# A change to a kernel

A Trainium2 kernel in raw Bass. Each change is traced through the code before it is run; then its result is given, and at the end why.

## The inputs

From the reference program:

~~~python
kernel_name = 'mk_seq_postln_d2_jaxref_r8_7fea7b'
~~~

The reference program's inputs, by name, type and shape:

~~~text
L0_attn_x: float32 [8, 256, 256]
L0_attn_in_proj_w: float32 [768, 256]
L0_attn_in_proj_b: float32 [768]
L0_attn_short_w: float32 [768, 1, 3]
L0_attn_short_b: float32 [768]
L0_attn_mlp_w0: float32 [64, 3]
L0_attn_mlp_b0: float32 [64]
L0_attn_sin_freq: float32 [1, 64]
L0_attn_mlp_w1: float32 [64, 64]
L0_attn_mlp_b1: float32 [64]
L0_attn_mlp_w2: float32 [64, 64]
L0_attn_mlp_b2: float32 [64]
L0_attn_mlp_w3: float32 [256, 64]
L0_attn_filter_bias: float32 [256]
L0_attn_out_proj_w: float32 [256, 256]
L0_attn_out_proj_b: float32 [256]
L0_ffn_W1: float32 [1024, 256]
L0_ffn_W2: float32 [256, 1024]
L0_ffn_W3: float32 [1024, 256]
L1_attn_Wq: float32 [256, 256]
L1_attn_Wk: float32 [256, 64]
L1_attn_Wv: float32 [256, 64]
L1_attn_Wo: float32 [256, 256]
L1_ffn_w_gate: float32 [256, 64]
L1_ffn_w_shared_up: float32 [256, 128]
L1_ffn_w_shared_down: float32 [64, 256]
L1_ffn_w_up: float32 [64, 256, 64]
L1_ffn_w_down: float32 [64, 32, 256]
~~~

## The kernel

This version passes the check below. Parts that the changes do not touch are left out, as marked.

~~~python
from contextlib import ExitStack
import concourse.bass as bass
from concourse import mybir
F32 = mybir.dt.float32
F32R = mybir.dt.float32r
BF16 = mybir.dt.bfloat16
ALU = mybir.AluOpType
ACT = mybir.ActivationFunctionType
AX_X = mybir.AxisListType.X
P = 128
NB, L, D = 8, 256, 256
TOK = NB * L
LT = L // P
DT = D // P
CH = 3 * D // P
FO = 64
HID = 1024
HT = HID // P
# ... lines 19 to 21 left out
E, EH, HS = 64, 32, 64
# ... lines 23 to 33 left out
def mixed_kernel(nc, x, xT, w_in, b_in, short_w, short_b, mlp_w0, mlp_b0, freq, mlp_w1, mlp_b1, mlp_w2, mlp_b2,
                 mlp_w3, filter_bias, w_out, b_out, w1, w3, w2, wqv, wo, wgate, ws_up, ws_down,
                 we_gate, we_val, we_down, mats, decay, pos_emb, expert_sel, out):
    with ExitStack() as ctx:
        def sb(name, shape, dt=F32):
            return ctx.enter_context(nc.sbuf_tensor(name, shape, dt))
# ... lines 40 to 64 left out
        def views(store, *shapes):
            got, at_word = [], 0
            for shape in shapes:
# ... lines 68 to 70 left out
                piece = store[:, at_word:at_word + n]
                dims = " ".join("abc"[:len(shape)])
                if len(shape) > 1:
                    piece = piece.rearrange(f"p ({dims}) -> p {dims}", **dict(zip("abc", shape)))
                got.append(piece)
# ... lines 76 to 79 left out
        win, u, uc, vT, vtok, Vr, Vi, Yr, pr0 = views(
            store_a, (DT, 3 * D), (CH, L + 2), (CH, L), (DT, L), (LT, D), (LT, D), (LT, D), (LT, D), (LT, D))
        store_b = sb("store_b", [P, 2 * DT * HID + HT * D])
        w1_sb, w3_sb, w2_sb = views(store_b, (DT, HID), (DT, HID), (HT, D))
# ... lines 84 to 86 left out
        w2_tmp, _ = views(store_c, (HT, D), (HT, D))
        prob = views(store_c, (HKV, 2 * L), (HKV, 2 * L))
        hT2, = views(store_c, (ET, L))
        xtok = sb("xtok", [P, NB * LT, D])
# ... lines 91 to 101 left out
        lnA, lnA_in = sb("lnA", [P, LT, D]), sb("lnA_in", [P, LT, D])
        x1T = sb("x1T", [P, DT, L])
        th = sb("th", [P, 2, L])
        hT = sb("hT", [P, HT, L])
        lnB, lnB_in = sb("lnB", [P, LT, D]), sb("lnB_in", [P, LT, D])
        decay_sb, taps = lnB, lnB_in
# ... lines 108 to 119 left out
        lnC, lnC_in = sb("lnC", [P, LT, D]), sb("lnC_in", [P, LT, D])
# ... lines 121 to 126 left out
        tsum = sb("tsum", [P, LT])
        picked = sb("picked", [P, LT, E], BF16)
        before = sb("before", [P, E], BF16)
# ... lines 130 to 138 stand in the diff
        bank = [ps[:, n, :] for n in range(8)]
        s_mat, s_filt, s_wa, s_x, s_xT, s_wb, s_w2l, s_wc, s_wd = (sem("s_" + n) for n in (
            "mat", "filt", "wa", "x", "xT", "wb", "w2l", "wc", "wd"))
# ... lines 142 to 146 left out
        i_ready = sem("i_ready")
        i_bias2 = sem("i_bias2")
        i_pads = sem("i_pads")
# ... lines 150 to 157 stand in the diff
            def __init__(self, eng, s, per=None):
                self.eng, self.s, self.per, self.n = eng, s, per, 0
            def begin(self, b):
                if self.n and self.per is None:
                    self.per = self.n
                self.b, self.n = b, 0
# ... lines 164 to 166 left out
            def settle(self):
                self.eng.wait_ge(self.s, self.n if self.per is None else self.b * self.per + self.n)
        def at(eng, name, b, k, per):
            eng.wait_ge(S[name], b * per + k)
        def ago(eng, name, b, k, per):
            if not (isinstance(b, int) and b == 0):
                eng.wait_ge(S[name], (b - 1) * per + k)
        def hold():
            nc.vector.memset(scratch[:, :], 0.0)
        def tiles(b):
            return bass.ds(b * LT, LT)
        def toks(b):
# ... lines 179 to 194 stand in the diff
            turn(3, 2, 1, 0)
            with eng.Fori(4, NB) as i:
                turn(i, i - 1, i - 2, i - 3)
            turn(None, NB - 1, NB - 2, NB - 3)
            turn(None, None, NB - 1, NB - 2)
            turn(None, None, None, NB - 1)
# ... lines 201 to 205 left out
        def each_batch(eng, step):
            step(0)
            with eng.Fori(1, NB) as b:
                step(b)
        block = ctx.enter_context(nc.Block())
        @block.sync
        def _(sp):
# ... lines 213 to 218 left out
            sp.dma_start(w2_sb[:, :, :], w2).then_inc(s_w2l, 16)
# ... lines 220 to 225 left out
            at(sp, "a_full", NB - 1, 9, 9)
            for dst, src in ((weg, we_gate), (wev, we_val)):
                sp.dma_start(dst, src).then_inc(s_wd, 16)
            at(sp, "b_full", NB - 1, 9, 10)
            for dst, src in ((esel, expert_sel), (wed, we_down)):
                sp.dma_start(dst, src).then_inc(s_wd, 16)
            with sp.Fori(0, NB) as b:
                at(sp, "d_ln", b, 2, 2)
                sp.dma_start(out[:, tiles(b), :], lnD[:, :, :]).then_inc(s_out, 16)
            sp.wait_ge(s_out, 16 * NB)
        @block.scalar
        def _(act):
# ... lines 238 to 246 left out
            def a_u(b, part):
                at(act, "a_full", b, part + 1, 9)
                ago(act, "a_yx" if part == 2 else "a_vT", b, 1, 1)
                for q in range(2):
                    m = 4 - 2 * part + q
                    nc.scalar.activation(u[:, m, 2:L + 2], halves(bank[0])[:, q, :], ACT.Identity,
                                         bias=bin_sb[:, m:m + 1])
                    last = nc.scalar.activation(uc[:, m, :], halves(bank[0])[:, q, :], ACT.Identity,
                                                bias=bias2[:, m:m + 1], scale=sw[:, 2, m:m + 1])
                last.then_inc(S["a_u"], 1)
            def a_vtok(b):
                at(act, "a_full", b, 4, 9)
                nc.scalar.activation(vtok[:, :, :], halves(bank[0]), ACT.Copy).then_inc(S["a_vtok"], 1)
            def a_spec(b, k):
                at(act, "a_full", b, 5 + k, 9)
                ago(act, "a_Yr", b, 1, 1)
                ago(act, "a_Yi", b, 1, 1)
                nc.scalar.activation((Vr, Vi)[k][:, :, :], halves(bank[0]), ACT.Copy)\
                    .then_inc(S[("a_Vr", "a_Vi")[k]], 1)
            def a_x1T(b):
                at(act, "a_full", b, 9, 9)
                ago(act, "b_full", b, 8, 10)
                nc.scalar.activation(x1T[:, :, :], halves(bank[0]), ACT.Copy).then_inc(S["a_x1T"], 1)
            def b_th(b, h):
                at(act, "b_full", b, h + 1, 10)
                if h >= 2:
                    at(act, "b_g", b, h - 1, 8)
                else:
                    ago(act, "b_g", b, h + 7, 8)
                nc.scalar.activation(th[:, h % 2, :], bank[1 + h % 2][:, 0:L], ACT.Tanh, scale=0.5)\
                    .then_inc(S["b_th"], 1)
            def b_x2T(b):
                at(act, "b_full", b, 10, 10)
                ago(act, "c_qv", b, 1, 1)
                nc.scalar.activation(x2T[:, :, :], halves(bank[2]), ACT.Copy).then_inc(S["b_x2T"], 1)
            def c_sq(b):
                at(act, "c_qv", b, 1, 1)
                ago(act, "c_ssum", b, 1, 1)
                for t in range(LT):
                    last = nc.scalar.activation(sq[:, t, :], bank[3 + t][:, 0:QV], ACT.Square, scale=DH ** -0.5)
                last.then_inc(S["c_sq"], 1)
                ago(act, "c_pv", b, 4, 4)
# ... lines 289 to 293 left out
                last.then_inc(S["c_v"], 1)
            def c_qtc(b):
                at(act, "c_qt", b, 1, 1)
                ago(act, "c_s", b, 4, 4)
                for h in range(HKV):
                    nc.scalar.activation(QT[:, h, :, :], halves(bank[3 + h]), ACT.Copy)
                for odd in range(2):
                    for r in (slice(0, 64), slice(64, 128)):
                        last = nc.scalar.activation(KT[r, odd::2, :], halves(bank[7])[64 * odd:64 * odd + 64], ACT.Copy)
                last.then_inc(S["c_qtc"], 1)
            def c_exp(b, n):
                at(act, "c_s", b, n + 1, 4)
                if n >= 2:
                    at(act, "c_pv", b, n - 1, 4)
                else:
                    ago(act, "c_pv", b, n + 3, 4)
                for h in range(0, HKV, 2):
                    last = nc.scalar.activation(prob[n % 2][:, h:h + 2, :], ps[:, 3 + h:5 + h, :], ACT.Exp)
                last.then_inc(S["c_p"], 1)
            def c_ss(b):
                at(act, "c_wo", b, 1, 1)
                at(act, "c_ms", b, 1, 1)
                for t in range(LT):
                    last = nc.scalar.activation(sq[:, t, 0:D], halves(bank[5])[:, t, :], ACT.Square,
                                                scale=D ** -0.5)
                last.then_inc(S["c_ss"], 1)
            def c_x3(b):
                at(act, "c_tr", b, 1, 1)
                nc.scalar.activation(x3s[:, :, :], halves(bank[5]), ACT.Copy)
                nc.scalar.activation(x3T[:, :, toks(b)], halves(bank[5]), ACT.Copy).then_inc(S["c_x3"], 1)
            def c_sc(b):
                at(act, "c_lg", b, 1, 1)
                ago(act, "c_pick", b, 1, 1)
                nc.scalar.activation(rep[:, :, :], bank[6][:, 0:LT * E].rearrange("p (t e) -> p t e", t=LT),
                                     ACT.Tanh, scale=0.5).then_inc(S["c_sc"], 1)
# ... lines 329 to 341 stand in the diff
                    at(act, "d_full", b, j + 1, ET + 1)
                    used(act, "d_g", b, j)
                    n = P if j < ET else HS
# ... lines 345 to 348 left out
        def _(pe):
            mm, tr = nc.tensor.matmul, nc.tensor.transpose
# ... lines 351 to 353 left out
            mm(bank[0][0:FO, 0:L], m0[:, :], pos_sb[:, :], start=True, stop=True).then_inc(i_pe, 1)
            pe.wait_ge(i_act, 1)
            mm(bank[0][0:FO, 0:L], m1[:, :], hf[:, :], start=True, stop=True).then_inc(i_pe, 1)
            pe.wait_ge(i_act, 2)
            mm(bank[0][0:FO, 0:L], m2[:, :], hf[:, :], start=True, stop=True).then_inc(i_pe, 1)
            pe.wait_ge(i_act, 3)
            for t in range(LT):
                last = mm(halves(bank[0])[:, t, :], hf[:, t * P:(t + 1) * P], m3[:, :], start=True, stop=True)
            last.then_inc(i_pe, 1)
            pe.wait_ge(i_dve, 20)
            for k, (first, wide) in enumerate((("cos_t", "cos_w"), ("msin_t", "msin_w"))):
                view = halves(bank[1 + k])
                mm(view[:, 0, :], mat[first][:, :], taps[:, 0, :], start=True, stop=True)
                mm(view[:, 1, :], mat[first][:, :], taps[:, 1, :], start=True, stop=False)
                last = mm(view[:, 1, :], mat[wide][:, :], taps[:, 0, :], start=False, stop=True)
            last.then_inc(i_pe, 1)
            pe.wait_ge(i_w2, 6)
            for q in range(HT // 2):
                mm(bank[4 + q][:, :], mat["had"][:, :], w2_tmp[:, 2 * q:2 * q + 2, :].rearrange("p a d -> p (a d)"),
# ... lines 373 to 376 left out
            def a_u(b, part):
                a_wait(b, part)
                for q in range(2):
                    m = 4 - 2 * part + q
                    for c in range(DT):
                        last = mm(halves(bank[0])[:, q, :], win[:, c, m * P:(m + 1) * P], xT0[:, c, toks(b)],
                                  start=c == 0, stop=c == DT - 1)
                last.then_inc(S["a_full"], 1)
            def a_wait(b, k):
                name, n, per = (("a_x1T", 1, 1), ("a_u", 1, 3), ("a_u", 2, 3), ("a_u", 3, 3), ("a_vtok", 1, 1),
                                ("a_Vr", 1, 1), ("a_Vi", 1, 1), ("a_yx", 1, 1), ("a_free", 1, 1))[k]
                (ago if k == 0 else at)(pe, name, b, n, per)
            def a_vT(b):
                a_wait(b, 3)
                at(pe, "a_vT", b, 1, 1)
                for t in range(LT):
                    for m in range(DT):
                        last = tr(halves(bank[0])[:, t, m * P:(m + 1) * P], vT[:, m, t * P:(t + 1) * P], ident[:, :])
                last.then_inc(S["a_full"], 1)
            def a_dft(b, k):
                a_wait(b, 4 + k)
                at(pe, "a_vtok", b, 1, 1)
                last = mm(bank[0][:, :], mat[("cos_t", "msin_t")[k]][:, :],
                          vtok[:, :, :].rearrange("p t d -> p (t d)"), start=True, stop=True)
                last.then_inc(S["a_full"], 1)
            def a_idft(b):
                a_wait(b, 6)
                at(pe, "a_Yr", b, 1, 1)
                at(pe, "a_Yi", b, 1, 1)
                for m in range(DT):
                    for t in range(LT):
                        o = halves(bank[0])[:, m, t * P:(t + 1) * P]
                        mm(o, Yr[:, t, m * P:(m + 1) * P], mat["icos"][:, :], start=True, stop=False)
                        last = mm(o, Yi[:, t, m * P:(m + 1) * P], mat["imsin"][:, :], start=False, stop=True)
                last.then_inc(S["a_full"], 1)
            def a_out(b):
                a_wait(b, 7)
                at(pe, "a_yx", b, 1, 1)
                for t in range(LT):
                    for m in range(DT):
                        last = mm(halves(bank[0])[:, t, :], yx[:, m, t * P:(t + 1) * P], wout[:, m, :],
                                  start=m == 0, stop=m == DT - 1)
                last.then_inc(S["a_full"], 1)
            def turn_rows(dst, src):
                for m in range(DT):
                    for t in range(LT):
                        last = tr(halves(dst)[:, m, t * P:(t + 1) * P], src[:, t, m * P:(m + 1) * P], ident[:, :])
                return last
            def a_tr(b):
                a_wait(b, 8)
                at(pe, "a_ln", b, 2, 2)
                turn_rows(bank[0], lnA).then_inc(S["a_full"], 1)
            def b_up(b, h):
                if h == 0:
                    at(pe, "a_x1T", b, 1, 1)
                if h >= 2:
                    at(pe, "b_h", b, h - 1, 8)
                elif h == 0:
                    ago(pe, "b_free", b, 1, 1)
                else:
                    ago(pe, "b_x2T", b, 1, 1)
                for q, w in enumerate((w1_sb, w3_sb)):
                    for c in range(DT):
# ... lines 440 to 454 stand in the diff
                turn_rows(bank[2], lnB).then_inc(S["b_full"], 1)
            def c_qv(b):
                at(pe, "b_x2T", b, 1, 1)
                ago(pe, "c_yn", b, 1, 1)
                for t in range(LT):
                    for c in range(DT):
                        last = mm(bank[3 + t][:, 0:QV], x2T[:, c, t * P:(t + 1) * P], wqv_sb[:, c, :],
                                  start=c == 0, stop=c == DT - 1)
                last.then_inc(S["c_qv"], 1)
# ... lines 464 to 470 stand in the diff
                           qpad[:, t, 2 * n:2 * n + 2, :].rearrange("p h s -> p (h s)"), ident[:, :])
                for p in range(2):
                    for t in range(LT):
                        last = tr(halves(bank[7])[:, p, t * P:(t + 1) * P],
                                  kpad[:, t, 2 * p:2 * p + 2, :, :].rearrange("p h s d -> p (h s d)"), ident[:, :])
                last.then_inc(S["c_qt"], 1)
            def c_s(b, n):
                if n == 0:
                    at(pe, "c_qtc", b, 1, 1)
                    at(pe, "c_ql", b, 1, 1)
                else:
                    at(pe, "c_p", b, n, 4)
                odd, t = n // 2, n % 2
                r = slice(64 * odd, 64 * odd + 64)
                for h in range(HKV):
                    last = mm(bank[3 + h][:, :], KT[r, h, t * P:(t + 1) * P],
                              QT[r, h, :, :].rearrange("p g n -> p (g n)"), start=True, stop=True)
                last.then_inc(S["c_s"], 1)
            def c_pv(b, n):
                at(pe, "c_p", b, n + 1, 4)
                if n == 2:
                    at(pe, "c_y", b, 1, 2)
                for h in range(HKV):
                    last = mm(bank[7][32 * h:32 * h + 32, :], vaug[:, n % 2, h, :], prob[n % 2][:, h, :],
                              start=n % 2 == 0, stop=n % 2 == 1, skip_group_check=True)
                last.then_inc(S["c_pv"], 1)
            def c_den(b):
                at(pe, "c_y", b, 2, 2)
                for p in range(2):
                    last = mm(bank[3 + p][:, :], mat["sumsel"][:, :],
                              yT[:, 2 * p:2 * p + 2, :].rearrange("p g n -> p (g n)"), start=True, stop=True)
                last.then_inc(S["c_den"], 1)
            def c_wo(b):
                at(pe, "c_yn", b, 1, 1)
                at(pe, "c_p", b, 4, 4)
                for t in range(LT):
                    for g in range(G):
                        last = mm(halves(bank[5])[:, t, :], yT[:, g, t * P:(t + 1) * P], wo_sb[:, g, :],
# ... lines 509 to 515 stand in the diff
                at(pe, "c_x3", b, 1, 1)
                for t in range(LT):
                    for c in range(DT):
                        last = mm(bank[6][:, t * E:(t + 1) * E], x3s[:, c, t * P:(t + 1) * P], wg_sb[:, c, :],
                                  start=c == 0, stop=c == DT - 1)
                last.then_inc(S["c_lg"], 1)
            def c_pos(b):
                at(pe, "c_pick", b, 1, 1)
                at(pe, "c_y", b, 2, 2)
                ago(pe, "c_before", b, 1, 1)
                if isinstance(b, int) and b == 0:
                    pe.wait_ge(i_pads, 1)
                mm(bank[7][:, 0:E], trib[:, :], picked[:, 0, :], start=True, stop=False)
                mm(bank[7][:, 0:E], onesb[:, :], before[:, :], start=False, stop=True)
                mm(bank[7][:, E:2 * E], trib[:, :], picked[:, 1, :], start=True, stop=False)
                mm(bank[7][:, E:2 * E], onesb[:, :], picked[:, 0, :], start=False, stop=False)
                mm(bank[7][:, E:2 * E], onesb[:, :], before[:, :], start=False, stop=True).then_inc(S["c_pos"], 1)
            def c_wtr(b):
                at(pe, "c_w", b, 1, 1)
                for t in range(LT):
                    last = tr(bank[7][:, t * P:(t + 1) * P], wtok[:, t, :], ident[:, :])
                last.then_inc(S["c_wtr"], 1)
            pe.wait_ge(s_wb, 32)
            pe.wait_ge(s_wc, 48)
            def s_then_pv(n):
                def step(b):
                    if n < 4:
                        c_s(b, n)
# ... lines 544 to 555 stand in the diff
            def down(b, j):
                at(pe, "d_h", b, j + 1, ET + 1)
                if j == 0:
                    ago(pe, "d_accd", b, 1, 1)
                for t in range(LT):
                    h = hT2[:, j, t * P:(t + 1) * P] if j < ET else hs[:, t * P:(t + 1) * P]
                    w = wed[:, j, :] if j < ET else wsd[:, :]
                    last = mm(bank[4 + t][:, 0:D], h, w, start=j == 0, stop=j == ET)
                if j == ET:
                    last.then_inc(S["d_acc"], 1)
            def d_experts(b):
                for j in range(ET + 1):
# ... lines 568 to 571 left out
                    o = halves(bank[2 * (j % 2)])
                    if j < ET:
                        for q, w in enumerate((weg, wev)):
                            for c in range(DT):
                                mm(o[:, q, :], w[:, c, j * P:(j + 1) * P], x3T[:, c, toks(b)],
                                   start=c == 0, stop=c == DT - 1)
                        last = mm(bank[1 + 2 * (j % 2)][:, 0:L], esel[:, j, :], gateT[:, toks(b)],
                                  start=True, stop=True)
                    else:
                        for q in range(2):
                            for c in range(DT):
                                last = mm(o[0:HS, q, :], wsu[:, c, (1 - q) * HS:(2 - q) * HS], x3T[:, c, toks(b)],
# ... lines 584 to 589 left out
        def _(dve):
            V = nc.vector
            setup = Chain(dve, i_dve)
            setup.begin(0)
# ... lines 594 to 609 left out
            setup.link(V.tensor_tensor(taps[:, :, :], halves(bank[0]), decay_sb[:, :, :], ALU.mult))
# ... lines 611 to 613 left out
            setup.link(V.tensor_copy(Kr[:, :, :], halves(bank[1])))
            setup.link(V.tensor_copy(Ki[:, :, :], halves(bank[2])))
# ... lines 616 to 622 left out
            for q in range(HT // 2):
                dve.wait_ge(i_w2pe, q + 1)
                last = V.tensor_copy(w2_sb[:, 2 * q:2 * q + 2, :], halves(bank[4 + q]))
            last.then_inc(i_w2done, 1)
            dve.wait_ge(i_w2done, 1)
            V.memset(scratch[:, :], 0.0).then_inc(i_ready, 1)
            dve.wait_ge(s_x, 16)
# ... lines 630 to 636 stand in the diff
                ch.settle()
                hold()
# ... lines 639 to 644 stand in the diff
                                    ALU.subtract, ALU.mult).then_inc(S[k + "_ln"], 1)
            def a_conv(b, part):
                ch = chains["A"]
                if part == 0:
                    ch.begin(b)
                at(dve, "a_u", b, part + 1, 3)
                for q in range(2):
                    m = 4 - 2 * part + q
                    ch.link(V.scalar_tensor_tensor(out=uc[:, m, :], in0=u[:, m, 1:L + 1], scalar=sw[:, 1, m:m + 1],
                                                   in1=uc[:, m, :], op0=ALU.mult, op1=ALU.add))
                ch.settle()
                for q in range(2):
                    m = 4 - 2 * part + q
                    ins = V.scalar_tensor_tensor(out=uc[:, m, :], in0=u[:, m, 0:L], scalar=sw[:, 0, m:m + 1],
                                                 in1=uc[:, m, :], op0=ALU.mult, op1=ALU.add)
                    if q == 0:
                        ch.link(ins)
                ins.then_inc(S["a_conv"], 1)
                if part == 1:
                    ch.settle()
                    at(dve, "a_conv", b, 2, 3)
                    V.tensor_tensor(vT[:, :, :], uc[:, 4:6, :], uc[:, 2:4, :], ALU.mult).then_inc(S["a_vT"], 1)
            def a_Yr(b):
                ch = chains["A"]
                at(dve, "a_Vr", b, 1, 1)
                at(dve, "a_Vi", b, 1, 1)
                ago(dve, "a_full", b, 7, 9)
# ... lines 672 to 682 left out
                V.tensor_tensor(Yr[:, 1, :], Yr[:, 1, :], pr[1][:, 0, :], ALU.subtract).then_inc(S["a_Yr"], 1)
            def a_yx(b):
                at(dve, "a_full", b, 7, 9)
# ... lines 686 to 698 stand in the diff
                if h == 0:
                    ch.begin(b)
                    ago(dve, "b_full", b, 9, 10)
                at(dve, "b_th", b, h + 1, 8)
                o = halves(bank[1 + h % 2])
                V.scalar_tensor_tensor(out=hT[:, h, :], in0=th[:, h % 2, :], scalar=1.0, in1=o[:, 0, :],
                                       op0=ALU.add, op1=ALU.mult).then_inc(S["b_g"], 1)
                at(dve, "b_g", b, h + 1, 8)
# ... lines 707 to 718 stand in the diff
                ch.begin(b)
                at(dve, "c_sq", b, 1, 1)
# ... lines 721 to 726 stand in the diff
                for t in range(LT):
                    V.tensor_tensor(qpad[:, t, :, :].rearrange("p h (s d) -> p h s d", d=DH),
                                    bank[3 + t][:, 0:HQ * DH].rearrange("p (h d) -> p h d", d=DH).unsqueeze(2)
# ... lines 730 to 740 left out
                V.tensor_tensor(parts[:, :, 1, :].bitcast(F32R), k, parts[:, :, 0, :], ALU.subtract)\
                    .then_inc(S["c_q"], 1)
            def c_ql(b):
                at(dve, "c_qtc", b, 1, 1)
# ... lines 745 to 750 left out
                last.then_inc(S["c_ql"], 1)
            def c_y(b, p):
                at(dve, "c_pv", b, 2 * p + 2, 4)
                if p == 0:
                    ago(dve, "c_wo", b, 1, 1)
                V.tensor_copy(yT[:, 2 * p:2 * p + 2, :], halves(bank[7])).then_inc(S["c_y"], 1)
            def c_yn(b):
                ch = chains["C"]
                at(dve, "c_den", b, 1, 1)
                for p in range(2):
                    ch.link(V.reciprocal(rsum[:, 2 * p:2 * p + 2, :], halves(bank[3 + p])))
# ... lines 762 to 774 stand in the diff
                                                  scalar=rms[:, t:t + 1], in1=xtok[:, bass.ds(b * LT + t, 1), :].rearrange("p o d -> p (o d)"),
                                                  op0=ALU.mult, op1=ALU.add)
                    if t == 0:
                        ch.link(last)
# ... lines 779 to 788 stand in the diff
                ch.settle()
                hold()
                for t in range(LT):
# ... lines 792 to 800 left out
                ago(dve, "c_before", b, 1, 1)
                ago(dve, "c_pos", b, 1, 1)
                V.tensor_tensor(picked[:, :, :], rep[:, :, :], sc[:, :, :], ALU.not_equal).then_inc(S["c_pick"], 1)
                ch.link(V.reciprocal(tsum[:, :], tsum[:, :]))
                at(dve, "c_pick", b, 1, 1)
                ch.link(V.tensor_tensor(sc[:, :, :], sc[:, :, :], picked[:, :, :], ALU.mult))
                ch.settle()
            def c_w(b):
                ch = chains["R"]
                at(dve, "c_pos", b, 1, 1)
                ago(dve, "c_wtr", b, 1, 1)
                pos = bank[7][:, 0:LT * E].rearrange("p (t e) -> p t e", t=LT)
                V_last = V.scalar_tensor_tensor(out=wtok[:, :, 0:E], in0=pos, scalar=float(CAP), in1=sc[:, :, :],
                                                op0=ALU.is_lt, op1=ALU.mult)
                ch.link(V_last)
                ch.settle()
                for t in range(LT):
                    last = V.tensor_scalar(wtok[:, t, 0:E], wtok[:, t, 0:E], tsum[:, t:t + 1], 0.5, ALU.mult, ALU.mult)
# ... lines 819 to 831 stand in the diff
                    n = P if j < ET else HS
                    o = halves(bank[2 * (j % 2)])
                    h = hT2[:, j, :] if j < ET else hs[:, :]
# ... lines 835 to 847 left out
                for t in range(LT):
                    last = V.tensor_tensor(lnC_in[:, t, :], bank[4 + t][:, 0:D],
# ... lines 850 to 852 left out
                for t in range(LT):
                    V.bn_stats(stat["D"][:, t, :], lnC_in[:, t, :]).then_inc(S["d_dve"], 1)
                at(dve, "d_dve", b, ET + LT, ET + LT)
                hold()
                for t in range(LT):
                    last = V.bn_aggr(mv["D"][:, t, :], stat["D"][:, t, :])
# ... lines 859 to 861 left out
                if not (isinstance(b, int) and b == 0):
                    dve.wait_ge(s_out, 16 * b)
                for t in range(LT):
                    V.tensor_scalar(lnD[:, t, :], lnC_in[:, t, :], mv["D"][:, t, 0:1], rstd["D"][:, t:t + 1],
# ... lines 866 to 868 left out
        def _(pool):
# ... lines 870 to 884 left out
            src, dst = w2_sb, w2_tmp
            for n, step in enumerate((1, 2, 4)):
                s = src[:, :, :].rearrange("p (o two i) d -> p o two i d", two=2, i=step)
                d = dst[:, :, :].rearrange("p (o two i) d -> p o two i d", two=2, i=step)
                for o in range(HT // (2 * step)):
# ... lines 890 to 896 left out
            for t in range(NB * LT):
                Gp.tensor_tensor(out=xtok[:, t, :], in0=xtok[:, t, :], in1=bout[:, :], op=ALU.add).then_inc(i_bout, 1)
            pool.wait_ge(i_bout, NB * LT)
            def rstd_of(key, b):
                k = key.lower()
                at(pool, k + "_var", b, 1, 1)
# ... lines 903 to 910 stand in the diff
                k = key.lower()
                at(pool, k + "_ln", b, 2, 2)
                Gp.tensor_copy(xtok[:, tiles(b), :], src[:, :, :]).then_inc(S[k + "_kept"], 1)
            def a_Yi(b):
                at(pool, "a_Vi", b, 1, 1)
                ago(pool, "a_full", b, 7, 9)
# ... lines 917 to 928 left out
                Gp.tensor_tensor(out=Yi[:, 1, :], in0=Yi[:, 1, :], in1=pr[2][:, 0, :], op=ALU.add)\
                    .then_inc(S["a_pool2"], 1)
                at(pool, "a_pool2", b, 4, 4)
# ... lines 932 to 941 stand in the diff
                ago(pool, "c_q", b, 1, 1)
# ... lines 943 to 949 stand in the diff
            def c_rows(b):
                at(pool, "c_ssum", b, 1, 1)
# ... lines 952 to 961 stand in the diff
                    .then_inc(S["c_cnt"], 1)
# ... lines 963 to 973 stand in the diff
                Gp.tensor_tensor(out=rstd["D"][:, :], in0=mv["D"][:, :, 1], in1=ln_eps[:, :], op=ALU.add)\
                    .then_inc(S["d_pool"], 1)
                at(pool, "d_pool", b, 1, 1)
                Gp.tensor_tensor(out=rstd["D"][:, :], in0=rstd["D"][:, :], in1=mhalf[:, 0:LT], op=ALU.pow)\
                    .then_inc(S["d_rstd"], 1)
            each_batch(pool, d_power)
def kernel(**inputs):
# ... lines 981 to 986 left out
    def rows(a):
# ... lines 988 to 991 left out
    up = v["L1_ffn_w_up"].transpose(1, 0, 2)
    x = v["L0_attn_x"].reshape(TOK, D)
    laid = {
        "x": rows(x), "xT": rows(x.T),
        "w_in": rows(v["L0_attn_in_proj_w"].T), "b_in": v["L0_attn_in_proj_b"].reshape(CH, P).T,
# ... lines 997 to 1002 left out
        "w_out": rows(v["L0_attn_out_proj_w"].T), "b_out": np.broadcast_to(v["L0_attn_out_proj_b"], (P, D)),
        "w1": rows(v["L0_ffn_W1"].T), "w3": rows(v["L0_ffn_W3"].T), "w2": rows(v["L0_ffn_W2"].T),
        "wqv": rows(np.concatenate([v["L1_attn_Wq"], v["L1_attn_Wv"]], axis=1)),
        "wo": wo_pad.reshape(P, G, D), "wgate": rows(v["L1_ffn_w_gate"]),
        "ws_up": rows(v["L1_ffn_w_shared_up"]), "ws_down": v["L1_ffn_w_shared_down"],
        "we_gate": rows(up[:, :, :EH].reshape(D, E * EH)), "we_val": rows(up[:, :, EH:].reshape(D, E * EH)),
        "we_down": rows(v["L1_ffn_w_down"].reshape(E * EH, D)),
# ... lines 1010 to 1017 left out
    square = {
# ... lines 1019 to 1024 left out
    pos = np.linspace(0.0, 1.0, L, dtype=np.float32)
    ang = np.float32(0.0001) * (np.float32(2 * math.pi) * np.linspace(0.0, L - 1.0, L, dtype=np.float32) / L)
    deltas = np.abs(np.linspace(math.log(0.01) / 1.5, math.log(0.01) / 0.3, D, dtype=np.float32))
    laid["mats"] = np.stack([square[m] for m in MATS]).astype(np.float32)
    laid["pos_emb"] = np.stack([pos, np.cos(ang), -np.sin(ang)]).astype(np.float32)
    laid["decay"] = rows(np.exp(-pos[:, None] * deltas[None, :]).astype(np.float32))
# ... lines 1031 to 1043 left out
    return r.results[0]["out_0"].reshape(NB, L, D)
~~~

## The check

Each version is built for the chip and then run in the instruction-level simulator with its race detector on. The run must end, and the outputs must be finite and agree with the reference within bounds. A version can fail by a data race, a semaphore race, a deadlock, NaN or inf, wrong values, a read of memory that it has not written, or a refusal by the build. The simulator fills memory that was never written with NaN and refuses most reads of bytes that still belong to an earlier tile. The race detector takes semaphore waits and drains, with what follows from them, as order. Queue order serves between TensorE's matmuls and transposes, except in the row-tile case below; on another engine it does not order a compute instruction's write after an earlier compute instruction's read, whatever the distance. It also counts as data races, when nothing orders them, two engines on one PSUM bank and 32-partition quadrant, reads included; two matmuls from different row tiles of one tiling mode into one bank and quadrant; and two Pool instructions in which different Q7 cores both read or both write the same 16 partitions, the cores being counted from each operand's start partition. A wait on an engine's compute instruction covers its earlier compute instructions. Most reads of SBUF or PSUM bytes last written under another tensor's name are refused, padding included.

## Change 1, to the kernel above

~~~diff
--- before.py
+++ after.py
@@ -130,9 +130,9 @@
         onesb = sb("onesb", [P, P], BF16)
         trib = sb("trib", [P, P], BF16)
         wtok = sb("wtok", [P, LT, P])
-        stat = {k: sb("stat" + k, [P, LT, 6]) for k in "ABCD"}
-        mv = {k: sb("mv" + k, [P, LT, 2]) for k in "ABCD"}
-        rstd = {k: sb("rstd" + k, [P, LT]) for k in "ABCD"}
+        stat = {k: sb("stat" + k, [P, LT, 6]) for k in "ABRD"}
+        mv = {k: sb("mv" + k, [P, LT, 2]) for k in "ABRD"}
+        rstd = {k: sb("rstd" + k, [P, LT]) for k in "ABRD"}
         lnD = lnB
         hs = sb("hs", [HS, L])
         ps = ctx.enter_context(nc.psum_tensor("ps", [P, 8, 512], F32))
@@ -150,8 +150,8 @@
         i_bout = sem("i_bout")
         names = """a_full a_free a_u a_conv a_vT a_vtok a_Vr a_Yr a_Yi a_yx a_ln a_x1T a_dve a_pool a_var a_rstd a_kept a_Vi a_pool2
                    b_full b_free b_th b_g b_h b_ln b_x2T b_dve b_pool b_var b_rstd b_kept
-                   c_qv c_sq c_ms c_rs c_q c_v c_qt c_qtc c_s c_p c_pv c_y c_den c_ssum c_yn c_wo c_ss c_rms c_wod c_ln c_tr c_x3
-                   c_dve c_pool c_var c_rstd c_kept c_lg c_sc c_pick c_pos c_posd c_w c_wtr c_gateT c_before c_cnt c_ql r_dve
+                   c_qv c_sq c_ms c_rs c_q c_v c_qt c_qtc c_s c_p c_pv c_y c_den c_ssum c_yn c_wo c_ss c_rms c_wod c_tr c_x3
+                   c_dve c_pool r_pool r_var r_rstd r_kept r_ln c_lg c_sc c_pick c_pos c_posd c_w c_wtr c_gateT c_before c_cnt c_ql r_dve
                    d_full d_free d_th d_h d_hs d_acc d_accd d_dve d_pool d_var d_rstd d_ln d_act d_g""".split()
         S = {n: sem(n) for n in names}
         class Chain:
@@ -179,16 +179,15 @@
             return bass.ds(b * L, L)
         def halves(t):
             return t.rearrange("p (a n) -> p a n", a=2)
-        ORDER = [("C", 0), ("R", 0), ("B", 0), ("A", 0), ("R", 1), ("B", 1), ("A", 1), ("B", 2), ("R", 2), ("B", 3),
-                 ("R", 3), ("C", 1), ("A", 2), ("B", 4), ("C", 2), ("A", 3), ("C", 3), ("A", 4), ("C", 4), ("A", 5),
-                 ("B", 5), ("C", 5), ("B", 6), ("C", 6), ("B", 7), ("A", 6), ("C", 7), ("B", 8), ("A", 7), ("C", 8),
-                 ("B", 9), ("A", 8)]
+        ORDER = """B.up0 R.ln1 A.u0 C.qv R.ln2 B.up1 R.tr A.u1 B.up2 R.logit B.up3 C.q A.u2 B.up4 C.qt A.vT R.route
+                   B.up5 A.real B.up6 A.imag B.up7 C.s0 B.down0 C.s1 A.back C.s2 A.out A.ln1 C.s3 C.s4 A.ln2 A.tr
+                   C.den B.down1 B.ln1 R.pos C.out C.square B.ln2 B.tr R.weight""".split()
         def layers(eng, steps):
             def turn(a, b, c, r):
-                for piece, k in ORDER:
-                    n = {"A": a, "B": b, "C": c, "R": r}[piece]
-                    if n is not None and steps[piece][k] is not None:
-                        steps[piece][k](n)
+                for step in ORDER:
+                    n = {"A": a, "B": b, "C": c, "R": r}[step[0]]
+                    if n is not None and step in steps:
+                        steps[step](n)
             turn(0, None, None, None)
             turn(1, 0, None, None)
             turn(2, 1, 0, None)
@@ -329,13 +328,12 @@
             def c_gateT(b):
                 at(act, "c_wtr", b, 1, 1)
                 nc.scalar.activation(gateT[:, toks(b)], bank[7][0:E, 0:L], ACT.Copy).then_inc(S["c_gateT"], 1)
-            layers(act, {
-                "A": [lambda b: a_u(b, 0), lambda b: a_u(b, 1), lambda b: a_u(b, 2), a_vtok,
-                      lambda b: a_spec(b, 0), lambda b: a_spec(b, 1), None, None, a_x1T],
-                "B": [lambda b, h=h: b_th(b, h) for h in range(HT)] + [None, b_x2T],
-                "C": [c_sq, c_qtc] + [lambda b, n=n: c_exp(b, n) for n in range(4)]
-                + [None, None, c_ss],
-                "R": [c_x3, c_sc, None, c_gateT]})
+            layers(act, {"A.u0": lambda b: a_u(b, 0), "A.u1": lambda b: a_u(b, 1), "A.u2": lambda b: a_u(b, 2),
+                         "A.vT": a_vtok, "A.real": lambda b: a_spec(b, 0), "A.imag": lambda b: a_spec(b, 1),
+                         "A.tr": a_x1T, "B.tr": b_x2T, "C.qv": c_sq, "C.qt": c_qtc, "C.square": c_ss,
+                         "R.tr": c_x3, "R.logit": c_sc, "R.weight": c_gateT,
+                         **{f"B.up{h}": lambda b, h=h: b_th(b, h) for h in range(HT)},
+                         **{f"C.s{n}": lambda b, n=n: c_exp(b, n) for n in range(4)}})
             at(act, "b_g", NB - 1, 8, 8)
             def d_gates(b):
                 for j in range(ET + 1):
@@ -440,15 +438,15 @@
                         last = mm(halves(bank[1 + h % 2])[:, q, :], w[:, c, h * P:(h + 1) * P], x1T[:, c, :],
                                   start=c == 0, stop=c == DT - 1)
                 last.then_inc(S["b_full"], 1)
-            def b_down(b):
+            def b_down(b, t):
                 at(pe, "b_h", b, HT, 8)
-                if isinstance(b, int) and b == 0:
+                if t == 0 and isinstance(b, int) and b == 0:
                     pe.wait_ge(i_w2done, 1)
-                for t in range(LT):
-                    for h in range(HT):
-                        last = mm(halves(bank[1])[:, t, :], hT[:, h, t * P:(t + 1) * P], w2_sb[:, h, :],
-                                  start=h == 0, stop=h == HT - 1)
-                last.then_inc(S["b_full"], 1)
+                for h in range(HT):
+                    last = mm(halves(bank[1])[:, t, :], hT[:, h, t * P:(t + 1) * P], w2_sb[:, h, :],
+                              start=h == 0, stop=h == HT - 1)
+                if t == LT - 1:
+                    last.then_inc(S["b_full"], 1)
             def b_tr(b):
                 at(pe, "b_h", b, HT, 8)
                 at(pe, "b_ln", b, 2, 2)
@@ -464,7 +462,8 @@
             def c_qt(b):
                 at(pe, "c_q", b, 1, 1)
                 at(pe, "c_v", b, 1, 1)
-                ago(pe, "c_gateT", b, 1, 1)
+                if not isinstance(b, int) or b >= 2:
+                    at(pe, "c_gateT", b, -1, 1)
                 for n in range(HQ // 2):
                     for t in range(LT):
                         tr(halves(bank[3 + n // 2])[:, n % 2, t * P:(t + 1) * P],
@@ -509,7 +508,7 @@
                                   start=g == 0, stop=g == G - 1)
                 last.then_inc(S["c_wo"], 1)
             def c_tr(b):
-                at(pe, "c_ln", b, 2, 2)
+                at(pe, "r_ln", b, 2, 2)
                 at(pe, "c_wod", b, 1, 1)
                 turn_rows(bank[5], lnC).then_inc(S["c_tr"], 1)
             def c_lg(b):
@@ -544,12 +543,14 @@
                     if n:
                         c_pv(b, n - 1)
                 return step
-            layers(pe, {
-                "A": [lambda b: a_u(b, 0), lambda b: a_u(b, 1), lambda b: a_u(b, 2), a_vT,
-                      lambda b: a_dft(b, 0), lambda b: a_dft(b, 1), a_idft, a_out, a_tr],
-                "B": [lambda b, h=h: b_up(b, h) for h in range(HT)] + [b_down, b_tr],
-                "C": [c_qv, c_qt] + [s_then_pv(n) for n in range(5)] + [c_den, c_wo],
-                "R": [c_tr, c_lg, c_pos, c_wtr]})
+            layers(pe, {"A.u0": lambda b: a_u(b, 0), "A.u1": lambda b: a_u(b, 1), "A.u2": lambda b: a_u(b, 2),
+                        "A.vT": a_vT, "A.real": lambda b: a_dft(b, 0), "A.imag": lambda b: a_dft(b, 1),
+                        "A.back": a_idft, "A.out": a_out, "A.tr": a_tr,
+                        "B.down0": lambda b: b_down(b, 0), "B.down1": lambda b: b_down(b, 1), "B.tr": b_tr,
+                        "C.qv": c_qv, "C.qt": c_qt, "C.den": c_den, "C.out": c_wo,
+                        "R.tr": c_tr, "R.logit": c_lg, "R.pos": c_pos, "R.weight": c_wtr,
+                        **{f"B.up{h}": lambda b, h=h: b_up(b, h) for h in range(HT)},
+                        **{f"C.s{n}": s_then_pv(n) for n in range(5)}})
             pe.wait_ge(s_wd, 16 * 6)
             at(pe, "c_gateT", NB - 1, 1, 1)
             at(pe, "c_wod", NB - 1, 1, 1)
@@ -630,7 +631,7 @@
             dve.wait_ge(i_pads, 1)
             dve.wait_ge(i_bout, NB * LT)
             chains = {k: Chain(dve, S[k.lower() + "_dve"]) for k in "ABCR"}
-            def norm(key, b, rows, normed):
+            def stats(key, b, rows):
                 ch, k = chains[key], key.lower()
                 for t in range(LT):
                     ch.link(V.bn_stats(stat[key][:, t, :], rows[:, t, :]))
@@ -639,6 +640,8 @@
                 for t in range(LT):
                     last = V.bn_aggr(mv[key][:, t, :], stat[key][:, t, :])
                 last.then_inc(S[k + "_var"], 1)
+            def norm(key, b, rows, normed):
+                k = key.lower()
                 at(dve, k + "_rstd", b, 1, 1)
                 for t in range(LT):
                     V.tensor_scalar(normed[:, t, :], rows[:, t, :], mv[key][:, t, 0:1], rstd[key][:, t:t + 1],
@@ -686,13 +689,14 @@
                 at(dve, "a_conv", b, 3, 3)
                 V.tensor_tensor(yx[:, :, :], halves(bank[0]), uc[:, 0:2, :], ALU.mult).then_inc(S["a_yx"], 1)
             def a_ln(b):
-                ch = chains["A"]
                 at(dve, "a_full", b, 8, 9)
-                ago(dve, "a_full", b, 9, 9)
-                ago(dve, "a_kept", b, 1, 1)
                 V.tensor_tensor(lnA_in[:, :, :], halves(bank[0]), xtok[:, tiles(b), :],
                                 ALU.add).then_inc(S["a_free"], 1)
                 at(dve, "a_free", b, 1, 1)
+                stats("A", b, lnA_in)
+            def a_ln2(b):
+                ago(dve, "a_full", b, 9, 9)
+                ago(dve, "a_kept", b, 1, 1)
                 norm("A", b, lnA_in, lnA)
             def b_h(b, h):
                 ch = chains["B"]
@@ -707,12 +711,14 @@
                 V.tensor_tensor(hT[:, h, :], hT[:, h, :], o[:, 1, :], ALU.mult).then_inc(S["b_h"], 1)
             def b_ln(b):
                 at(dve, "b_full", b, 9, 10)
-                ago(dve, "b_full", b, 10, 10)
-                ago(dve, "b_kept", b, 1, 1)
                 at(dve, "a_kept", b, 1, 1)
                 V.tensor_tensor(lnB_in[:, :, :], halves(bank[1]), xtok[:, tiles(b), :], ALU.add)\
                     .then_inc(S["b_free"], 1)
                 at(dve, "b_free", b, 1, 1)
+                stats("B", b, lnB_in)
+            def b_ln2(b):
+                ago(dve, "b_full", b, 10, 10)
+                ago(dve, "b_kept", b, 1, 1)
                 norm("B", b, lnB_in, lnB)
             def c_q(b):
                 ch = chains["C"]
@@ -721,6 +727,8 @@
                 ago(dve, "c_rs", b, 1, 1)
                 V.tensor_reduce(ms[:, :, :], sq[:, :, :].rearrange("p t (h d) -> p t h d", d=DH), AX_X, ALU.add)\
                     .then_inc(S["c_ms"], 1)
+            def c_split(b):
+                ch = chains["C"]
                 at(dve, "c_rs", b, 1, 1)
                 at(dve, "c_v", b, 1, 1)
                 ago(dve, "c_qt", b, 1, 1)
@@ -762,13 +770,13 @@
                 ch.settle()
                 V.tensor_tensor(yT[:, :, :], yT[:, :, :], rsum[:, :, :], ALU.mult).then_inc(S["c_yn"], 1)
             def c_ln(b):
-                ch = chains["C"]
                 at(dve, "c_ss", b, 1, 1)
                 ago(dve, "c_rms", b, 1, 1)
                 V.tensor_reduce(ssq[:, :], sq[:, :, 0:D], AX_X, ALU.add).then_inc(S["c_ssum"], 1)
+            def r_ln(b):
+                ch = chains["R"]
+                ch.begin(b)
                 at(dve, "c_rms", b, 1, 1)
-                ago(dve, "c_tr", b, 1, 1)
-                ago(dve, "c_kept", b, 1, 1)
                 at(dve, "b_kept", b, 1, 1)
                 for t in range(LT):
                     last = V.scalar_tensor_tensor(out=lnC_in[:, t, :], in0=halves(bank[5])[:, t, :],
@@ -779,10 +787,13 @@
                 last.then_inc(S["c_wod"], 1)
                 ch.settle()
                 at(dve, "c_wod", b, 1, 1)
-                norm("C", b, lnC_in, lnC)
+                stats("R", b, lnC_in)
+            def r_ln2(b):
+                ago(dve, "c_tr", b, 1, 1)
+                ago(dve, "r_kept", b, 1, 1)
+                norm("R", b, lnC_in, lnC)
             def c_route(b):
                 ch = chains["R"]
-                ch.begin(b)
                 at(dve, "c_sc", b, 1, 1)
                 ago(dve, "c_w", b, 1, 1)
                 ch.link(V.tensor_scalar(sc[:, :, :], rep[:, :, :], 0.5, 0.5, ALU.mult, ALU.add))
@@ -819,13 +830,13 @@
                     if t == 0:
                         ch.link(last)
                 last.then_inc(S["c_w"], 1)
-            layers(dve, {
-                "A": [lambda b: a_conv(b, 0), lambda b: a_conv(b, 1), lambda b: a_conv(b, 2), None, None,
-                      a_Yr, a_yx, a_ln, None],
-                "B": [lambda b, h=h: b_h(b, h) for h in range(HT)] + [b_ln, None],
-                "C": [c_q, c_ql, None, None, lambda b: c_y(b, 0), None, lambda b: c_y(b, 1), c_yn, c_ln],
-                "R": [None, c_route, c_w, None]})
-            at(dve, "c_kept", NB - 1, 1, 1)
+            layers(dve, {"A.u0": lambda b: a_conv(b, 0), "A.u1": lambda b: a_conv(b, 1), "A.u2": lambda b: a_conv(b, 2),
+                         "A.imag": a_Yr, "A.back": a_yx, "A.ln1": a_ln, "A.ln2": a_ln2, "B.ln1": b_ln, "B.ln2": b_ln2,
+                         "C.qv": c_q, "C.q": c_split, "C.qt": c_ql, "C.s2": lambda b: c_y(b, 0),
+                         "C.s4": lambda b: c_y(b, 1), "C.den": c_yn, "C.square": c_ln,
+                         "R.ln1": r_ln, "R.ln2": r_ln2, "R.route": c_route, "R.pos": c_w,
+                         **{f"B.up{h}": lambda b, h=h: b_h(b, h) for h in range(HT)}})
+            at(dve, "r_kept", NB - 1, 1, 1)
             def d_hidden(b):
                 for j in range(ET + 1):
                     at(dve, "d_th", b, j + 1, ET + 1)
@@ -903,8 +914,7 @@
                 ago(pool, k + "_ln", b, 2, 2)
                 Gp.tensor_tensor(out=rstd[key][:, :], in0=mv[key][:, :, 1], in1=ln_eps[:, :], op=ALU.add)\
                     .then_inc(S[k + "_pool"], 1)
-                per = 3 if key == "C" else 1
-                at(pool, k + "_pool", b, per, per)
+                at(pool, k + "_pool", b, 1, 1)
                 Gp.tensor_tensor(out=rstd[key][:, :], in0=rstd[key][:, :], in1=mhalf[:, 0:LT], op=ALU.pow)\
                     .then_inc(S[k + "_rstd"], 1)
             def keep(key, b, src):
@@ -932,10 +942,8 @@
                 Gp.tensor_tensor(out=Yi[:, 1, :], in0=Yi[:, 1, :], in1=pr[3][:, 0, :], op=ALU.add)\
                     .then_inc(S["a_Yi"], 1)
             def a_rows(b):
-                rstd_of("A", b)
                 keep("A", b, lnA)
             def b_rows(b):
-                rstd_of("B", b)
                 keep("B", b, lnB)
             def c_rs(b):
                 at(pool, "c_ms", b, 1, 1)
@@ -943,7 +951,7 @@
                 for t in range(LT):
                     last = Gp.tensor_tensor(out=rs[:, t, :], in0=ms[:, t, :], in1=rms_eps[:, :], op=ALU.add)
                 last.then_inc(S["c_pool"], 1)
-                at(pool, "c_pool", b, 1, 3)
+                at(pool, "c_pool", b, 1, 2)
                 for t in range(LT):
                     last = Gp.tensor_tensor(out=rs[:, t, :], in0=rs[:, t, :], in1=mhalf[:, :], op=ALU.pow)
                 last.then_inc(S["c_rs"], 1)
@@ -952,10 +960,10 @@
                 ago(pool, "c_wod", b, 1, 1)
                 Gp.tensor_tensor(out=rms[:, :], in0=ssq[:, :], in1=rms_eps[:, 0:LT], op=ALU.add)\
                     .then_inc(S["c_pool"], 1)
-                at(pool, "c_pool", b, 2, 3)
+                at(pool, "c_pool", b, 2, 2)
                 Gp.tensor_tensor(out=rms[:, :], in0=rms[:, :], in1=mhalf[:, 0:LT], op=ALU.pow).then_inc(S["c_rms"], 1)
-                rstd_of("C", b)
-                keep("C", b, lnC)
+            def r_rows(b):
+                keep("R", b, lnC)
             def c_before(b):
                 at(pool, "c_pos", b, 1, 1)
                 Gp.tensor_tensor(out=before[:, :], in0=before[:, :], in1=picked[:, 0, :], op=ALU.add)\
@@ -963,11 +971,9 @@
                 at(pool, "c_cnt", b, 1, 1)
                 Gp.tensor_tensor(out=before[:, :], in0=before[:, :], in1=picked[:, 1, :], op=ALU.add)\
                     .then_inc(S["c_before"], 1)
-            layers(pool, {
-                "A": [None, None, None, None, None, a_Yi, None, a_rows, None],
-                "B": [None] * 8 + [b_rows, None],
-                "C": [c_rs] + [None] * 7 + [c_rows],
-                "R": [None, None, c_before, None]})
+            layers(pool, {"A.imag": a_Yi, "A.ln1": lambda b: rstd_of("A", b), "A.ln2": a_rows,
+                          "B.ln1": lambda b: rstd_of("B", b), "B.ln2": b_rows, "C.qv": c_rs, "C.square": c_rows,
+                          "R.ln1": lambda b: rstd_of("R", b), "R.ln2": r_rows, "R.pos": c_before})
             def d_power(b):
                 at(pool, "d_var", b, 1, 1)
                 ago(pool, "d_ln", b, 2, 2)
~~~

### Trace

1. The diff in order.
- `stat`, `mv`, `rstd`: key C becomes R, with the same shapes.
- Semaphores: `c_ln` goes; `r_pool r_var r_rstd r_kept r_ln` come.
- `ORDER`/`layers`: named steps replace index pairs, in a new order for all four engines.
- act table: renamed steps.
- `b_down`: split by t; bank 1, `b_full`.
- `c_qt`: the wait on `c_gateT` goes from `ago(...1,1)` to `at(...,-1,1)`; banks 3 to 7.
- `c_tr` waits `r_ln`; PE table renamed.
- `norm` split into `stats` and `norm`; `a_ln`, `b_ln`, `c_q`, `c_ln` split into two steps each; chain R begins in `r_ln`.
- Pool: `c_pool` per batch 3 to 2, `rstd_of` and `keep` become separate steps.

2. Names and counts. `stats("R")` increments `r_var`, `rstd_of("R")` waits on it and increments `r_pool` and `r_rstd`, `norm` waits `r_rstd` and increments `r_ln` LT = 2 times, and `keep` waits `r_ln` at 2 and increments `r_kept`. `c_pool` now has one increment in `c_rs` and one in `c_rows`, so waits (1,2) and (2,2) fit. `ch.begin(b)` for R has moved to `r_ln`, which comes before `c_route` and `c_w` in every turn. The counts agree.

3. `b_down`. Only t = 1 increments `b_full`, so one batch gives 8 + 1 + 1 = 10. Bank 1 was last read by `b_h(6)`; both halves wait `b_h` at 8. `start` of t = 1 clears written-bits of the bank, but the t = 0 group is already finished, so no partial sum is lost. Closed.

4. Do the earlier writes of `lnA_in`, `lnB_in`, `lnC_in` race the previous `norm` reads on the same engine?
- A: `a_ln(b)` waits `a_full` at 9b+8. On PE this follows `a_tr(b-1)`, which waited `a_ln` at 2. Covered.
- B: `b_full` at 10b+9 follows `b_tr(b-1)`, which waited `b_ln`. Covered.
- R: `r_ln(b)` waits `c_rms(b)`, produced by Pool at C.square of the previous turn, after R.ln2 there, whose `keep` waited `r_ln` of b-1. Covered.

5. Cycles. Inside a turn, PE waits in R.tr on DVE's R.ln2, which DVE meets earlier in `ORDER`. A.tr needs A.ln2, which needs Pool's A.ln1. DVE's A.ln2 comes after C.s4 on both engines, and `c_y` of C.s4 needs only PE's C.s4, which PE issues before A.tr. The old `c_qt` wait, `ago(pe, "c_gateT", b)`, would need batch b-1, whose R.weight now ends the same turn, so the weaker count avoids a cycle. No deadlock seen.

6. Bank 7 under the weaker wait. `at(pe, "c_gateT", b, -1, 1)` asks for b-1, meaning batches 0 to b-2. In the turn with C = b, R = b-1, the last bank 7 user before C.qt is `c_wtr(b-2)`, read by `c_gateT(b-2)`: covered. Later `c_pos(b-1)` waits only `c_y` of b-1, yet `c_y(b)` also reads bank 7. `c_den(b)` comes before R.pos on PE and has `at(pe, "c_y", b, 2, 2)`. Closed.

7. The old wait also covered other banks. `c_qt` writes `bank[3 + n // 2]` for n in range(HQ // 2). `c_qtc` reads `bank[3 + h]` for h in HKV, and the four 32-row outputs of `c_pv` and the `kpad` slices give HKV = 4, so the banks are 3 to 6. Bank 5: `c_x3(b-1)` reads it on ScalarE, and `c_lg(b-1)` on PE waits `c_x3` before C.qt. Covered. Banks 3 and 4: `c_split`'s reads of QV are followed by `c_q`, on which `c_qt` waits, and ScalarE's are behind `c_v`.

8. Bank 6: `c_lg(b-1)` writes it at R.logit, and ScalarE's `c_sc(b-1)` reads it: `nc.scalar.activation(rep[:, :, :], bank[6][:, 0:LT * E]...)`. Does anything put that read before `c_qt(b)` writing bank 6 with n = 6, 7?
 Middle turn, say i = 5: A = 5, B = 4, C = 3, R = 2. ScalarE order: R.logit (`c_sc(2)`), then B.up3 (`b_th(4,3)`). DVE order: B.up3, whose `b_h` waits `at(dve, "b_th", b, h + 1, 8)` with h = 3, then C.q (`c_split`), which gives `c_q`. PE's `c_qt(3)` waits `c_q`. So `c_sc(2)` precedes `b_th(4,3)`, then `b_h(4,3)`, then `c_q(3)`, then `c_qt(3)`. A wait on an engine's compute instruction covers its earlier compute instructions, so this closes, but only through layer B.

9. The same check in each turn outside the loop.
- turn(2,1,0,None): no R, so no `c_sc`.
- turn(3,2,1,0): B = 2, chain present.
- turn(None,7,6,5): B = 7, chain present.
- turn(None,None,7,6): B is None while C = 7 and R = 6. The B.up3 steps are skipped on every engine.

10. The turn (None, None, 7, 6) by hand.
- PE: C.qv(7), R.tr(6), R.logit(6), C.qt(7). `c_qt(7)` waits `c_q` at 8, `c_v` at 8, and `c_gateT` at 7 - 1 = 6, which is batches 0 to 5.
- ScalarE: C.qv(7) (`c_sq`, `c_v`), R.tr(6) (`c_x3`), R.logit(6) (`c_sc`). `c_v(7)` is issued before `c_sc(6)`, so it says nothing about it.
- DVE: R.ln1(6), C.qv(7) (`c_ms`), R.ln2(6), C.q(7), C.qt(7), R.route(6). The wait on `c_sc(6)` sits in R.route, after `c_q(7)`. `c_split` waits `c_rs`, `c_v` and the older `c_qt`.
- Pool: R.ln1(6), C.qv(7) (`c_rs`, which waits `c_ms` and the older `c_q`), R.ln2(6). None depends on `c_sc(6)`.
 Thus PE's own R.logit precedes `c_qt(7)`, but the ScalarE read that follows `c_lg(6)` is not awaited before PE overwrites bank 6. Both touch the same partitions and bank.

11. Could an unprinted line close it? Lines 730 to 740 lie inside `c_split` and are not shown; only a wait there reaching `c_sc(6)` or later ScalarE work could help. `c_qt` is printed in full and has no other wait. The Trainium skill's PSUM page says TensorE and ScalarE on one bank and quadrant at once is a `PSUM_COLLISION`, and that hardware does not arbitrate. Columns differ partly or not, the bank rule applies; in fact `c_qt` covers bank columns 0 to 511, so the bytes overlap too.

12. Remaining places. `c_s(7,0)` waits `c_qtc(7)`, which ScalarE issues after `c_sc(6)`, so its writes are safe. `c_lg(6)` over bank 6 follows `c_exp(6)` through `c_wo`'s wait on `c_p` at 4. In the final turn C is None, so `c_qt` is absent.

13. Weighing. The loop turns are ordered through B.up3. The drain turn loses that link, and the unordered pair is the ScalarE bank 6 read of batch 6 against the transposes of batch 7. An order-based detector does not need the two to meet in time. No deadlock or wrong count was found ahead of it. The forecast is a data race on PSUM bank 6.

Verdict before the run: it fails with a data race (chance of passing: 10 in 100).

### Result

The version failed with a data race.

~~~text
PsumBankConflict: PSUM bank conflict (core 0): PE WRITE(ps) and the earlier Activation READ(ps) both use PSUM bank 6, partitions 0-31, and nothing orders them: the earlier instruction is Activation instruction #396 and engine PE is only synchronized with Activation instructions through #395.
Prior Instruction I-678 : ACT Activation wait:S[c_pick]>=6 out=[dt.float32@rep_set:[[128, 128], [1, 128]]] in=[dt.float32@ps_set+3072:[[4096, 128], [1, 128]], 0, 0.5, 0] func=ActivationFunctionType.Tanh  update:S[c_sc]++1
Current Instruction I-1983 :  PE Matmult out=[dt.float32@ps_set+3072:[[4096, 128], [1, 128]]] in=[dt.float32@m_ident_set:[[128, 128], [1, 128]], dt.float32@store_q_set+768:[[2048, 128], [1, 128]]] start_tensor_calc=True stop_tensor_calc=True is_transpose=True tile_size=(128, 128) tile_position=(0, 0) 
~~~

## Trying a fix

Step 10 already found this fault. The prior read I-678, with `S[c_pick]>=6`, is `c_sc(6)` on bank 6; I-1983 is the n = 6, t = 0 transpose of `c_qt(7)`. PE's waits reach Activation #395, while the read is #396, so `c_qt` must await `c_sc`.

~~~diff
--- before.py
+++ after.py
@@ -463,4 +463,5 @@
                 at(pe, "c_q", b, 1, 1)
                 at(pe, "c_v", b, 1, 1)
+                ago(pe, "c_sc", b, 1, 1)
                 if not isinstance(b, int) or b >= 2:
                     at(pe, "c_gateT", b, -1, 1)
~~~

`ago` asks for count b, which is `c_sc` of batches 0 to b-1, so the bank 6 read ends before the transposes in the drain turn too. `c_lg(b-1)` is issued earlier on PE, and `c_sc(b-1)` needs only `c_pick` of the batch before, made one turn earlier, so no cycle arises. Banks 3, 4, 5 and 7 have their own waits. A second hidden fault in another drain turn is the remaining risk. Chance of passing: 88 in 100.

The patched version passed the check.

The pass confirms that the added wait closes the reported pair, with no fault behind it that this check finds; the patched version was not run on a chip. It cures the fault and keeps the whole change. It gives up only the freedom of `c_qt(b)` to start before `c_sc(b-1)` has ended. The forecast's "needs only" is loose: `c_sc` also waits `c_lg`, which the same sentence places earlier on PE.

## Why change 1 failed

The rule, that two engines on one bank and quadrant need order, is the checker's and the Trainium skill's PSUM page's. On a chip an overlap in time raises `PSUM_COLLISION`, and the same 128 columns could be overwritten before they are read (not run).

Before the change `ago(pe, "c_gateT", b, 1, 1)` protected these lines: it waited for `c_gateT` of batch b-1, which ScalarE issues after `c_sc` of that batch.

The trace in hindsight. The forecast was right, for the reported cause. Step 10 decided it, after steps 8 and 9 found that the order runs through B.up3 and vanishes when B is None.

Step 1 is false in two details on which the forecast does not rest: `c_ln` became three steps (`c_ln`, `r_ln`, `r_ln2`), not two, and the semaphores `c_var`, `c_rstd` and `c_kept` went as well as `c_ln`. Step 11 left open whether the unprinted lines of `c_split` hold a wait that reaches `c_sc(6)`; the message, with PE synchronized only through #395, settles that none does. The pass of the patched version, which adds a wait and removes none, supports step 5's finding of no deadlock.

To carry over. When a wait is weakened in a reordered software pipeline, list every bank that the old wait protected and trace each one's replacement order in the prologue and drain turns too, where a layer carrying that order may be absent.
